# A change to a kernel

A Trainium2 kernel in raw Bass. Each change is traced through the code before it is run; then its result is given, and at the end why.

## The inputs

From the reference program:

~~~python
kernel_name = 'mk_gnn_resnorm_d1_gnn_r8_6eca3b'
~~~

The reference program's inputs, by name, type and shape:

~~~text
x: float32 [6250, 160]
src: int32 [100000]
dst: int32 [100000]
edge_attr_3: float32 [100000, 3]
edge_attr_64: float32 [100000, 64]
node_vec1: float32 [6250, 1]
L0_gnn_ln1_w0: float32 [64]
L0_gnn_ln1_b0: float32 [64]
L0_gnn_ln1_w1: float32 [32]
L0_gnn_ln2_w0: float32 [64]
L0_gnn_ln2_b0: float32 [64]
L0_gnn_ln2_w1: float32 [32]
L0_gnn_msrc_ws: float32 [64, 64]
L0_gnn_msrc_wv: float32 [32, 32]
L0_gnn_mdst_ws: float32 [64, 64]
L0_gnn_mdst_bs: float32 [64]
L0_gnn_mdst_wv: float32 [32, 32]
L0_gnn_rw1: float32 [64, 64]
L0_gnn_rb1: float32 [64]
L0_gnn_rg1: float32 [64]
L0_gnn_rbe1: float32 [64]
L0_gnn_rw2: float32 [64, 64]
L0_gnn_rb2: float32 [64]
L0_gnn_rg2: float32 [64]
L0_gnn_rbe2: float32 [64]
L0_gnn_rw3: float32 [64, 224]
L0_gnn_roff: float32 [224]
L0_gnn_lin_ws: float32 [96, 128]
L0_gnn_lin_bs: float32 [128]
L0_gnn_lin_wv: float32 [128, 32]
L0_gnn_alpha_dot: float32 [8, 8]
L0_gnn_proj_ws: float32 [64, 64]
L0_gnn_proj_bs: float32 [64]
L0_gnn_proj_wv: float32 [32, 32]
L0_gnn_f1_ws: float32 [64, 192]
L0_gnn_f1_bs: float32 [192]
L0_gnn_f1_wv: float32 [32, 64]
L0_gnn_f2_ws: float32 [128, 64]
L0_gnn_f2_bs: float32 [64]
L0_gnn_f2_wv: float32 [64, 32]
~~~

## The kernel

This version passes the check below. Parts that the changes do not touch are left out, as marked.

~~~python
import concourse.bass as bass
from concourse import mybir
from contextlib import ExitStack
F32 = mybir.dt.float32
BF16 = mybir.dt.bfloat16
I32 = mybir.dt.int32
ALU = mybir.AluOpType
ACT = mybir.ActivationFunctionType
AX = mybir.AxisListType
N, E = 6250, 100000
C0, C1 = 64, 32
CV = 3 * C1
C = C0 + CV
H = 8
M0, M1 = 128, 64
P = 125
G = 8
# ... lines 18 to 23 left out
SUMS = H + C
R_MAX, R_DST = SUMS, SUMS + H
BIG = 1e30
# ... lines 27 to 43 stand in the diff
    ap = ap.unsqueeze(axis)
    shape = list(ap.shape)
    shape[axis] = n
    return ap.broadcast_to(shape)
def build(nc, inp, out):
    ctx = ExitStack()
    with ctx:
        def sb(name, shape, dt=F32):
            return ctx.enter_context(nc.sbuf_tensor(name, shape, dt))
# ... lines 53 to 59 left out
        ones3 = sb("ones3", [3, 128], BF16)
        bias3 = sb("bias3", [3, B_END], BF16)
        ln1 = sb("ln1", [CV, 3])
        ln2 = sb("ln2", [CV, 3])
        mlp_affine = sb("mlp_affine", [128, 8])
        w_node_s = sb("w_node_s", [C0, 128])
# ... lines 66 to 75 stand in the diff
        w_f1_v = sb("w_f1_v", [CV, 192])
        w_f2_s = sb("w_f2_s", [M0, C0])
        w_f2_v = sb("w_f2_v", [CV, 2, CV])
        minus_half = sb("minus_half", [P, 16])
        idx_all = sb("idx_all", [P, GROUPS, 2 * G], I32)
        dst_all = sb("dst_all", [P, GROUPS, G])
# ... lines 82 to 85 left out
        area = sb("area", [128, AREA])
        top = [0]
        def part(parts, *dims, dt=F32, reset=False):
            if reset:
                top[0] = 0
            n = 1
            for d in dims:
                n *= d
            words = n if dt != BF16 else (n + 1) // 2
            ap = area[0:parts, top[0]:top[0] + words]
            top[0] += words
            assert top[0] <= AREA, top[0]
            if dt != F32:
                ap = ap.bitcast(dt)
            names = "abcd"[:len(dims)]
            if len(dims) > 1:
                ap = ap.rearrange(f"p ({' '.join(names)}) -> p {' '.join(names)}",
                                  **{m: d for m, d in zip(names[1:], dims[1:])})
            return ap
        K = TILES // 100
# ... lines 106 to 124 left out
        bias_row = part(1, B_END)
        bias_rest = part(1, B_END)
        bias_parts = part(1, 3, B_END, dt=BF16)
# ... lines 128 to 139 stand in the diff
        x_sum = part(P, NT)
        x_mean = part(P, NT)
# ... lines 142 to 174 left out
        dst_row = [part(P, G, P, dt=I32) for q in (0, 1)]
        dst_th = [part(G * H, P, dt=I32) for q in (0, 1)]
        idx = [part(P, 2 * G, dt=I32) for q in (0, 1)]
        dst_col = [part(P, G) for q in (0, 1)]
        rhat = [part(P, G, RDIR) for q in (0, 1)]
# ... lines 180 to 186 left out
        mlp_y = part(128, 4, P)
        h1_t = part(128, 4, P)
# ... lines 189 to 198 stand in the diff
        run_mask = part(G * H, P + 1)
        run_fwd = part(G * H, P)
# ... lines 201 to 209 stand in the diff
        last_max = part(100, K, HALF)
        chan = part(HALF, 2, TILES)
# ... lines 212 to 223 left out
        ps = [ctx.enter_context(nc.psum_tensor(f"ps{i}", [128, 512], F32)) for i in range(8)]
        PM = ps[0]
        PR, PW, PT, PL, PO = ps[1], ps[2], (ps[3], ps[4]), (ps[5], ps[6]), ps[7]
# ... lines 227 to 239 left out
        def W(name):
            return inp["L0_gnn_" + name]
        S = {}
        for name in (
            "zeroed", "weights_loaded", "weight_step", "bias_moved", "consts_made", "nat_loaded", "nat_cast",
            "cols_turned", "cols_kept", "vec_step", "vec_root", "search_step", "search_ready", "search_loaded",
            "x_loaded_0", "x_loaded_1", "norm_step", "x_var_ready", "x_rstd_ready", "x_norm_ready", "node_turned",
            "affine_ready", "node_projected", "table_ready", "stored_0", "stored_1",
# ... lines 248 to 254 stand in the diff
            "rows_ready", "rows_stored_0", "rows_stored_1",
            "last_loaded", "last_spread", "last_turned", "last_copied", "carry_step", "carry_exp_in", "carry_exp", "carry_done",
# ... lines 257 to 264 left out
        def done(h, q, lag, n, k, back=0):
            return h * (2 * n) + ((q - lag) * n + k + 1 - back)
        def turn(h, q, lag, n=16):
            return h * n + ((q - lag) // 2 + 1) * n
        def wait(eng, name, count):
            if isinstance(count, int) and count <= 0:
                return
            eng.wait_ge(S[name], count)
        def alone(eng, name, count):
            wait(eng, name, count)
            if not isinstance(count, int):
                eng.sem_inc(S["waits_passed"])
# ... lines 277 to 295 left out
            eng.drain().then_inc(S[name], 1)
            eng.wait_ge(S[name], 5)
# ... lines 298 to 304 stand in the diff
        def _(sp):
            def load(dst, src):
                sp.dma_start(dst, src, allow_slow_non_contiguous=True).then_inc(S["weights_loaded"], 16)
                loads[0] += 1
            def row(name):
                return W(name).unsqueeze(0)
# ... lines 311 to 315 left out
            for w, b, v, dst in (("ln1_w0", "ln1_b0", "ln1_w1", ln1), ("ln2_w0", "ln2_b0", "ln2_w1", ln2)):
                load(dst[0:C0, 0:1], W(w).unsqueeze(1))
                load(dst[0:C0, 1:2], W(b).unsqueeze(1))
                for d in range(3):
                    load(dst[C1 * d:C1 * (d + 1), 2:3], W(v).unsqueeze(1))
            load(w_node_s[:, 0:64], W("msrc_ws"))
            load(w_node_s[:, 64:128], W("mdst_ws"))
            for d in range(3):
# ... lines 324 to 331 stand in the diff
                         W("proj_wv").rearrange("(h k) n -> k h n", k=4)[k])
            for k in range(8):
                load(w_proj_s[8 * k:8 * k + 8, :], W("proj_ws").rearrange("(h k) n -> k h n", k=8)[k])
            for half in (0, 1):
                rows = slice(64 * half, 64 * half + 64)
                load(w_mlp[rows, 0, rows], W("rw1"))
                load(w_mlp[rows, 1, rows], W("rw2"))
                for c, v in enumerate(("rg1", "rbe1", "rg2", "rbe2")):
# ... lines 340 to 349 stand in the diff
                load(bias_row[:, B_MLP2 + 64 * t:B_MLP2 + 64 * t + 64], row("rb2"))
            for t in range(2):
                for at, lo, hi in W_ORDER:
                    load(bias_row[:, B_W + W_TILE * t + at:B_W + W_TILE * t + at + hi - lo], row("roff")[:, lo:hi])
            load(bias_row[:, B_PROJ:B_PROJ + 64], row("proj_bs"))
# ... lines 355 to 363 left out
            sp.wait_ge(S["weight_step"], WEIGHT_STEPS)
# ... lines 365 to 381 left out
            def step(h, q, live):
                if live(-1):
                    alone(sp, "es_turned", done(h, q, 1, 1, 0))
                    sp.dma_start(es_in[1 - q], es_v[h * 2 + (q + 1)]).then_inc(S[f"es_loaded_{1 - q}"], 16)
                if live(4):
                    alone(sp, "rows_ready", done(h, q, 4, G // 2, G // 2 - 1))
                    alone(sp, "max_kept", done(h, q, 4, 2, 1))
# ... lines 389 to 395 stand in the diff
                        S[f"meta_loaded_{1 - q}"], 16)
# ... lines 397 to 424 left out
        def _(pool):
# ... lines 426 to 490 left out
        def _(act):
            barrier(act, "prologue_over")
            def affine(u, w, count):
                wait(act, "node_turned" if w is ln1 else "tile_turned", count)
                nc.scalar.activation(tile_s[0:C0, u], PT[u][0:C0, 0:P], ACT.Identity, bias=w[0:C0, 1:2],
                                     scale=w[0:C0, 0:1]).then_inc(S["affine_ready" if w is ln1 else "tile_copied"], 1)
                nc.scalar.activation(tile_v[0:CV, u, 0], PT[u][0:CV, P:2 * P], ACT.Copy,
                                     scale=w[0:CV, 2:3]).then_inc(S["affine_ready" if w is ln1 else "tile_copied"], 1)
            def node_step(h, q, more):
                for t in range(NT):
                    u = (q * NT + t) % 2
                    wait(act, "node_projected", done(h, q, 0, NT, t, back=2))
# ... lines 503 to 506 left out
                    nc.scalar.copy(table[q][:, t], PL[u][0:P, 0:2 * C]).then_inc(S["table_ready"], 1)
            node_groups(act, node_step)
            barrier(act, "node_pass_over")
            def step(h, q, live):
                for j in range(G):
                    if live(0) and j == 0:
                        wait(act, "mlp_out", done(h, q, 1, 2, 0))
                        wait(act, "es_turned", done(h, q, 0, 1, 0))
                        nc.scalar.copy(es_t, PM[:, 0:4 * P].rearrange("p (a e) -> p a e", a=4)).then_inc(
                            S["es_copied"], 1)
                    if live(0) and j in (1, 4):
                        wait(act, "mlp_ss_ready", done(h, q, 0, 2, j // 4, back=1))
# ... lines 519 to 521 left out
                    if live(0) and j in (3, 6):
                        k = j // 6
                        wait(act, "mlp_h_ready", done(h, q, 0, 2, k, back=1))
                        wait(act, "mlp_turned", done(h, q, 0, 2, k))
                        turned = PM[:, 0:4 * P].rearrange("p (a e) -> p a e", a=4)
                        nc.scalar.activation(mlp_tanh, turned, ACT.Tanh, bias=mlp_affine[:, 5 + 2 * k:6 + 2 * k],
                                             scale=mlp_affine[:, 4 + 2 * k:5 + 2 * k]).then_inc(S["mlp_act_ready"], 1)
                        nc.scalar.activation(mlp_y, turned, ACT.Identity, bias=mlp_affine[:, 1 + 2 * k:2 + 2 * k],
                                             scale=mlp_affine[:, 2 * k:1 + 2 * k]).then_inc(S["mlp_act_ready"], 1)
                    lag, k = behind(j, LAG_SUM)
                    if live(lag) and k % 2 == 1:
# ... lines 533 to 535 left out
                        wait(act, "sums_ready", done(h, q, lag, G, k))
                        nc.scalar.copy(run_rows[r][:, k - 1:k + 1, 0:SUMS],
                                       PO[0:P, 0:2 * SUMS].rearrange("p (t c) -> p t c", t=2)).then_inc(
                            S["rows_ready"], 1)
                    lag, k = behind(j, LAG_T)
# ... lines 541 to 558 stand in the diff
            barrier(act, "edge_pass_over")
# ... lines 560 to 563 left out
            def last_pass(h, q, more):
                wait(act, "merge_in", done(h, q, 0, 1, 0))
                nc.scalar.activation(piece_e, piece_d, ACT.Exp).then_inc(S["merge_exp"], 1)
                for t in range(NT):
                    u = (q * NT + t) % 2
                    wait(act, "tile_turned", done(h, q, 0, 3 * NT, t))
                    wait(act, "projected", done(h, q, 0, NT, t, back=2) if t >= 2 else 0)
                    nc.scalar.copy(tile_s[0:C0, u], PT[u][0:C0, 0:P]).then_inc(S["tile_copied"], 1)
                    nc.scalar.copy(tile_v[0:CV, u, 0], PT[u][0:CV, P:2 * P]).then_inc(S["tile_copied"], 1)
                for t in range(NT):
                    u = (q * NT + t) % 2
                    wait(act, "f1_ready", done(h, q, 0, NT, t, back=2) if t >= 2 else 0)
                    affine(u, ln2, done(h, q, 0, 3 * NT, NT + t))
                    wait(act, "ff_scaled", done(h, q, 0, NT, t))
                    wait(act, "ff_ready", done(h, q, 0, 2 * NT, 2 * t + 1, back=4))
                    nc.scalar.activation(ff_t[:, u], ff_g[:, u, 0:192], ACT.Tanh, scale=0.5).then_inc(S["ff_tanh"], 1)
                for t in range(NT):
                    u = (q * NT + t) % 2
                    wait(act, "tile_turned", done(h, q, 0, 3 * NT, 2 * NT + t))
                    wait(act, "f2_ready", done(h, q, 0, NT, t, back=2) if t >= 2 else 0)
                    nc.scalar.copy(tile_s[:, u], PT[u][:, 0:P]).then_inc(S["tile_copied"], 1)
                    nc.scalar.copy(tile_v[0:CV, u], PT[u][0:CV, P:3 * P].rearrange("p (a e) -> p a e", a=2)).then_inc(
# ... lines 586 to 588 left out
        def _(pe):
            def mm(o, lhs_t, rhs, start=False, stop=False):
                return nc.tensor.matmul(o, lhs_t, rhs, start=start, stop=stop)
            def turn_tile(o, i, n):
                return nc.tensor.transpose(o, i, ident[0:n, 0:n])
            def bias(o, at, n, stop=False):
                return mm(o, ones3[:, 0:P], bias3[:, at:at + n], start=True, stop=stop)
            pe.wait_ge(S["consts_made"], 5)
            pe.wait_ge(S["nat_cast"], 2)
            for c in range(6):
                for b in range(4):
                    k = (c % 2) * 4 + b
                    nat = nat_f[:, c // 2, k] if c < 4 else spread(nat_f[:, 1, k, 0:1], 2, P)[:, 0, :]
                    turned = turn_tile(ps[c][0:P, 100 * b:100 * b + 100], nat, 100)
                turned.then_inc(S["cols_turned"], 1)
            pe.wait_ge(S["nat_loaded"], 48)
            for c in range(6):
# ... lines 606 to 608 left out
                for b in range(4):
                    turned = turn_tile(bank[0:P, 100 * b:100 * b + 100], nat_v[:, (c % 2) * 4 + b, :, c // 2], 100)
# ... lines 611 to 614 left out
            def node_step(h, q, more):
                for t in range(NT + 1):
# ... lines 617 to 622 left out
                    if t > 0:
                        u = (q * NT + t - 1) % 2
                        wait(pe, "affine_ready", done(h, q, 0, 2 * NT, 2 * t - 1))
                        wait(pe, "table_ready", done(h, q, 0, NT, t - 1, back=2))
# ... lines 627 to 631 left out
                        mm(o[:, C + C0:2 * C], tile_v[0:CV, u, 0], w_node_v[:, CV:2 * CV], stop=True).then_inc(
# ... lines 633 to 635 left out
            def mlp(h, q, k, j):
# ... lines 637 to 641 left out
                wait(pe, "mlp_n_ready", done(h, q, 0, 2, k, back=1))
# ... lines 643 to 646 left out
            def step(h, q, live):
                for j in range(G):
                    if live(0) and j == 0:
                        wait(pe, "mlp_act_ready", done(h, q, 1, 4, 3))
                        wait(pe, f"es_loaded_{q}", turn(h, q, 0))
                        for a in range(4):
                            turned = turn_tile(PM[:, P * a:P * a + P],
                                               es_in[q][:, 2 * a:2 * a + 2].rearrange("p t c -> p (t c)"), P)
                        turned.then_inc(S["es_turned"], 1)
# ... lines 656 to 659 left out
                    if live(0) and j in (3, 6):
# ... lines 661 to 666 left out
                        for a in range(4):
                            turned = turn_tile(PM[:, P * a:P * a + P],
                                               mlp_n[:, 2 * a:2 * a + 2].rearrange("p t c -> p (t c)"), P)
                        turned.then_inc(S["mlp_turned"], 1)
                    if live(1) and j % 2 == 0:
                        r = 1 - q
                        wait(pe, "prods_ready", done(h, q, 1, 2 * G, 2 * j - 1))
                        wait(pe, "mlp_h_ready", done(h, q, 1, 2, 1))
                        bias(PW[0:P, 0:2 * W_TILE], B_W, 2 * W_TILE)
                        last_mm = mm(PW[0:P, 0:2 * W_TILE], h2_t[r][:, j // 2], w3[:, :], stop=True)
                        last_mm.then_inc(S["w_ready"], 1)
# ... lines 678 to 703 stand in the diff
                        u = k % 2
# ... lines 705 to 717 stand in the diff
                    if live(2) and j == 5:
                        alone(pe, "max_ready", done(h, q, 2, 1, 0))
                        turn_tile(run_b, run_max, G * H).then_inc(S["max_turned"], 1)
# ... lines 721 to 724 left out
            for b in range(K // 4):
                for k in range(4):
                    cols = slice(100 * k, 100 * k + 100)
                    rows = last[:, 4 * b + k]
# ... lines 729 to 731 left out
                    turned = turn_tile(ps[6 + b][0:HALF, cols], spread(rows[:, R_DST:R_DST + 1], 2, HALF)[:, 0, :], 100)
                turned.then_inc(S["last_turned"], 1)
            pe.wait_ge(S["carry_done"], 1)
            for k in range(K):
                o = ps[k]
                col = scan_x.rearrange("p x (a k) -> p x k a", k=K)[:, :, k]
                turn_tile(o[0:100, 0:HALF], col[:, 0], HALF)
                turn_tile(o[0:100, HALF:SUMS], col[0:SUMS - HALF, 1], SUMS - HALF)
                turn_tile(o[0:100, R_MAX:R_MAX + H], scan_m[0:H].rearrange("p (a k) -> p k a", k=K)[:, k], H).then_inc(S["carry_turned"], 1)
            barrier(pe, "carry_over")
            def last_pass(h, q, more):
# ... lines 743 to 748 left out
                def turn_agg(t, u):
                    if t == 0:
                        wait(pe, "agg_ready", done(h, q, 0, 1, 0))
                    wait(pe, "tile_copied", done(h, q, 0, 6 * NT, 2 * t - 1, back=2))
                    turn_tile(PT[u][0:CV, P:2 * P], agg[:, t, H + C0:SUMS], P)
                    turn_tile(PT[u][0:C0, 0:P], agg[:, t, H:H + C0], P).then_inc(S["tile_turned"], 1)
                def project(t, u):
# ... lines 756 to 760 left out
                    mm(o[:, C0:C], tile_v[0:CV, u, 0], w_proj_v[:, :], stop=True).then_inc(S["projected"], 1)
                def turn_norm(t, u):
# ... lines 763 to 765 left out
                    wait(pe, "tile_copied", done(h, q, 0, 6 * NT, 2 * NT + 2 * t - 1, back=2))
                    turn_tile(PT[u][0:CV, P:2 * P], x_norm[0][:, t, C0:C], P)
                    turn_tile(PT[u][0:C0, 0:P], x_norm[0][:, t, 0:C0], P).then_inc(S["tile_turned"], 1)
# ... lines 769 to 799 left out
        def _(dve):
# ... lines 801 to 803 left out
                def link(ins):
                    count[0] += 1
                    ins.then_inc(S[name], 1)
                    dve.wait_ge(S[name], count[0])
# ... lines 808 to 816 left out
            for c in range(4):
                dve.wait_ge(S["cols_turned"], c + 1)
                at = c * 4
# ... lines 820 to 842 left out
            v.tensor_tensor(rh[:, :, 0:3], flat, spread(vec_inv, 2, 3), ALU.mult).then_inc(S["vec_step"], 1)
# ... lines 844 to 848 left out
            with dve.Fori(0, NODE_GROUPS) as i:
                links = [0]
                def search(ins):
                    links[0] += 1
                    ins.then_inc(S["search_step"], 1)
                    dve.wait_ge(S["search_step"], i * SEARCH_STEPS + links[0])
# ... lines 855 to 867 left out
            dve.wait_ge(S["weights_loaded"], 16 * LOADS)
# ... lines 869 to 877 left out
            link(v.tensor_scalar(w_f2_v[:, :, :], w_f2_v[:, :, :], 0.5, None, ALU.mult))
            link(v.tensor_scalar(mlp_affine[:, 4:8], mlp_affine[:, 0:4], 0.5, None, ALU.mult))
            mlp_bias = bias_row[:, B_MLP1:B_W].rearrange("p (l t c) -> p l t c", l=2, t=G)
            link(v.tensor_reduce(bias_mean, mlp_bias, AX.X, ALU.add))
# ... lines 882 to 900 stand in the diff
            link(v.tensor_tensor(bias_row, bias_rest, bias_parts[:, 1], ALU.subtract))
            link(v.tensor_copy(bias_parts[:, 2], bias_row))
# ... lines 903 to 920 left out
            def node_step(h, q, more):
                links = [0]
                def link(ins):
                    links[0] += 1
                    ins.then_inc(S["norm_step"], 1)
                    dve.wait_ge(S["norm_step"], h * (2 * NORM_STEPS) + (q * NORM_STEPS + links[0]))
# ... lines 927 to 930 left out
                assert links[0] == NORM_STEPS, links[0]
            node_groups(dve, node_step)
# ... lines 933 to 940 stand in the diff
                    p = j // 2
# ... lines 942 to 946 left out
                    if j == 0 and live(1):
# ... lines 948 to 953 stand in the diff
                    r = 1 - q
                    pair = slice(2 * p, 2 * p + 2)
                    mv = feat[:, :, C0:C]
                    if ea and j % 2 == 0:
                        if p == 0:
                            wait(dve, f"gathered_{r}", turn(h, q, 1, 16 * 2 * G))
                        wait(dve, "prods_ready", done(h, q, 1, 2 * G, 4 * p - 1))
                        wait(dve, "dots_in", done(h, q, 1, G // 2, p - 1))
# ... lines 962 to 974 stand in the diff
                            wait(dve, "rhat_ready", done(h, q, 1, 1, 0))
                        wait(dve, "sum_ready", done(h, q, 1, G // 2, p))
                        wait(dve, "dots_ready", done(h, q, 1, G // 2, p - 1))
# ... lines 978 to 1033 stand in the diff
                        wait(dve, "mlp_var_ready", done(h, q, 0, 2, k, back=1))
                        wait(dve, "mlp_squared", done(h, q, 0, 2, k))
                        v.tensor_reduce(mlp_ss, mlp_sq, AX.X, ALU.add).then_inc(S["mlp_ss_ready"], 1)
                        wait(dve, "mlp_rstd_ready", done(h, q, 0, 2, k, back=1))
# ... lines 1038 to 1040 left out
                    if live(0) and j in (2, 5):
                        k = j // 5
                        wait(dve, "mlp_turned", done(h, q, 0, 2, k, back=1))
# ... lines 1044 to 1046 left out
                    if live(0) and j in (3, 6):
# ... lines 1048 to 1051 left out
                        else:
                            wait(dve, "w_ready", done(h, q, 2, G // 2, G // 2 - 1))
# ... lines 1054 to 1060 stand in the diff
                        wait(dve, f"meta_loaded_{q}", turn(h, q, 2, 32))
                        v.tensor_tensor(run_ne[:, 0:P - 1], dst_th[q][:, 1:P], dst_th[q][:, 0:P - 1],
# ... lines 1063 to 1078 left out
                    if live(2) and j == 6:
                        wait(dve, "prob_ready", done(h, q, 3, 1, 0))
                        wait(dve, "max_turned", done(h, q, 2, 1, 0))
                        back = run_b.rearrange("p (t h) -> p t h", t=G)
                        v.tensor_tensor(logit_d, logit[q], back, ALU.subtract).then_inc(S["logit_d_ready"], 1)
                        wait(dve, f"rows_stored_{q}", turn(h, q, 4))
                        v.tensor_copy(run_rows[q][:, :, R_MAX:R_MAX + H], back).then_inc(S["max_kept"], 1)
                        wait(dve, "cols_ready", done(h, q, 2, 1, 0))
# ... lines 1087 to 1095 stand in the diff
            link = chain("carry_step")
            def by_tile(ap):
                return ap.rearrange("p (a k) -> p a k", k=K)
            dve.wait_ge(S["last_loaded"], 16)
            v.tensor_copy(last_max.rearrange("p t (k h) -> p t k h", h=H),
                          spread(last[:, :, R_MAX:R_MAX + H], 2, HALF // H)).then_inc(S["last_spread"], 1)
# ... lines 1102 to 1141 left out
            def last_pass(h, q, more):
                links = [0]
                def link(ins):
                    links[0] += 1
                    ins.then_inc(S["last_step"], 1)
                    dve.wait_ge(S["last_step"], h * (2 * LAST_STEPS) + (q * LAST_STEPS + links[0]))
# ... lines 1148 to 1234 left out
~~~

## The check

Each version is built for the chip and then run in the instruction-level simulator with its race detector on. The run must end, and the outputs must be finite and agree with the reference within bounds. A version can fail by a data race, a semaphore race, a deadlock, NaN or inf, wrong values, a read of memory that it has not written, or a refusal by the build. The simulator fills memory that was never written with NaN and refuses most reads of bytes that still belong to an earlier tile. The race detector takes semaphore waits and drains, with what follows from them, as order. Queue order serves between TensorE's matmuls and transposes, except in the row-tile case below; on another engine it does not order a compute instruction's write after an earlier compute instruction's read, whatever the distance. It also counts as data races, when nothing orders them, two engines on one PSUM bank and 32-partition quadrant, reads included; two matmuls from different row tiles of one tiling mode into one bank and quadrant; and two Pool instructions in which different Q7 cores both read or both write the same 16 partitions, the cores being counted from each operand's start partition. A wait on an engine's compute instruction covers its earlier compute instructions. Most reads of SBUF or PSUM bytes last written under another tensor's name are refused, padding included.

## Change 1, to the kernel above

~~~diff
--- before.py
+++ after.py
@@ -27,17 +27,25 @@
 EPS = 1e-5
 SQ3 = 3.0 ** 0.5
 SQ2 = 2.0 ** 0.5
-B_NODE, B_MLP1, B_MLP2, B_W, B_LIN, B_PROJ, B_F1, B_F2, B_END = 0, 320, 832, 1344, 1792, 2208, 2368, 2560, 2720
+B_NODE, B_MLP1, B_MLP2, B_W, B_PROJ, B_F1, B_F2, B_END = 0, 320, 832, 1344, 1792, 1952, 2144, 2304
 W_TILE = 224
-PROD = 352
-LIN = 416
+PROD = 4 * 128
+ONE, REST = C0 + C1, 128
+LIN = 328
+LIN_S = 200
 MSG = LIN - 64
-PAY = SUMS + 3 * CV
+PAY = SUMS + CV
 RDIR = 7
 LAG_T, LAG_LIN, LAG_ATT, LAG_PAY, LAG_SUM = 2, 3, 4, 16, 17
 W_ORDER = ((0, 0, 64), (64, 160, 192), (96, 64, 128), (160, 128, 160), (192, 192, 224))
 PIECES = 16 * 2 * NT
-LOADS, WEIGHT_STEPS, SEARCH_STEPS, NORM_STEPS, LAST_STEPS = 109, 31, 12, 9, 25
+LOADS, WEIGHT_STEPS, SEARCH_STEPS, NORM_STEPS, LAST_STEPS = 112, 32, 12, 9, 25
+REST_BLOCKS = ((0, 0, C0, CV, SQ3),) + tuple(
+    (C0 + C1 * b, lo, lo + C1, C1 * d, factor)
+    for b, (lo, d, factor) in enumerate(
+        [(C0, d, 1.0) for d in range(3)]
+        + [(C0 + C1, (d + 2) % 3, SQ3 / SQ2) for d in range(3)]
+        + [(C0 + C1, (d + 1) % 3, SQ3 / SQ2) for d in range(3)]))
 CARRY_ROWS = 2 + 8
 PEEL, LOOP_END, STEPS = 6, GROUPS - 2, GROUPS + 4
 def spread(ap, axis, n):
@@ -66,10 +74,8 @@
         w_node_v = sb("w_node_v", [CV, 192])
         w_mlp = sb("w_mlp", [128, 2, 128])
         w3 = sb("w3", [128, 2 * W_TILE])
-        w_lin = sb("w_lin", [CV, 192])
-        w_a = sb("w_a", [C0, C1])
-        w_b = sb("w_b", [CV, CV])
-        w_c = sb("w_c", [CV, CV])
+        w_lin = sb("w_lin", [128, LIN_S])
+        w_rest = sb("w_rest", [128, 3, 128])
         w_proj_s = sb("w_proj_s", [C0, C0])
         w_proj_v = sb("w_proj_v", [CV, CV])
         w_f1_s = sb("w_f1_s", [C0, 192])
@@ -128,12 +134,9 @@
         bias_mean = part(1, 2, G)
         mlp_mean = part(128, 2)
         w3_raw = part(128, 2 * W_TILE)
-        lin_raw = part(CV, 128)
-        adot = part(CV, 64)
-        linv_a = part(C0, C1)
-        linv_b = part(CV, CV)
-        linv_c = part(CV, CV)
-        lin_b_raw = part(1, 128)
+        lin_raw = part(CV + 1, 128)
+        adot = part(CV + 1, 64)
+        raw_rest = part(128, 3, C1)
         x_in = [part(P, NT, C, reset=(q == 0)) for q in (0, 1)]
         x_sq = part(P, NT, C)
         x_norm = [part(P, NT, C) for q in (0, 1)]
@@ -189,10 +192,11 @@
         h2_t = [part(128, 4, P) for q in (0, 1)]
         feat = part(P, 2, C + C1)
         dot_in = part(P, 2, CV)
+        prod_u = part(P, 2, CV)
         prod = [part(P, 2, PROD) for q in (0, 1)]
-        prod_t = [part(CV, 4, P) for q in (0, 1)]
-        att_tanh = [part(P, 64) for q in (0, 1)]
-        att_u = [part(P, 64) for q in (0, 1)]
+        prod_t = [part(128, 4, P) for q in (0, 1)]
+        att_tanh = [part(P, 2, 64) for q in (0, 1)]
+        att_u = part(P, 2, 64)
         msg = [part(P, G, MSG) for q in (0, 1)]
         logit = [part(P, G, H) for q in (0, 1)]
         run_ne = part(G * H, P)
@@ -201,9 +205,9 @@
         run_max = part(G * H, P)
         logit_d = part(P, G, H)
         prob = [part(P, G, H) for q in (0, 1)]
-        prob_r = [part(P, G, RDIR, H) for q in (0, 1)]
-        eq = [part(P, P) for q in (0, 1)]
-        pay = [part(P, PAY) for q in (0, 1)]
+        prob_r = [part(P, G, 3, H) for q in (0, 1)]
+        eq = [part(P, 2, P) for q in (0, 1)]
+        pay = [part(P, 2, PAY) for q in (0, 1)]
         run_rows = [part(P, G, ROW) for q in (0, 1)]
         HALF = 88
         last = part(100, K, ROW, reset=True)
@@ -248,7 +252,7 @@
             "es_loaded_0", "es_loaded_1", "meta_loaded_0", "meta_loaded_1", "gathered_0", "gathered_1",
             "idx_ready", "rhat_ready", "es_turned", "es_copied", "mlp_out", "mlp_squared", "mlp_ss_ready",
             "mlp_var_ready", "mlp_rstd_ready", "mlp_n_ready", "mlp_turned", "mlp_act_ready", "mlp_h_ready",
-            "edge_consts", "sum_ready", "dots_in", "dots_ready", "w_ready", "prods_ready", "prods_turned",
+            "edge_consts", "sum_ready", "dots_in", "dots_ready", "w_ready", "cross_in", "prods_ready", "prods_turned",
             "prods_copied", "lin_ready", "att_tanh_ready", "msg_ready", "att_u_ready", "logits_ready",
             "cols_ready", "run_ne_ready", "mask_ready", "logits_turned", "fwd_ready", "max_ready", "max_turned",
             "max_kept", "logit_d_ready", "prob_ready", "prob_r_ready", "eq_ready", "pay_ready", "sums_ready",
@@ -298,7 +302,7 @@
         def one(g):
             return bass.ds(g, 1)
         loads = [0]
-        ZERO_TILES = (w_mlp[:, :, :], w3_raw, w_node_v[:, :], linv_b, linv_c, w_proj_v[:, :], w_f1_v[:, :], w_f2_v[:, :, :], bias_row)
+        ZERO_TILES = (w_mlp[:, :, :], w3_raw, w_node_v[:, :], w_lin[:, :], w_rest[:, :, :], w_proj_v[:, :], w_f1_v[:, :], w_f2_v[:, :, :], bias_row)
         ZEROED = len(ZERO_TILES) + 1
         block = ctx.enter_context(nc.Block())
         @block.sync
@@ -324,8 +328,6 @@
                 rows = slice(C1 * d, C1 * (d + 1))
                 load(w_node_v[rows, C1 * d:C1 * (d + 1)], W("msrc_wv"))
                 load(w_node_v[rows, CV + C1 * d:CV + C1 * (d + 1)], W("mdst_wv"))
-                load(linv_b[rows, C1 * d:C1 * (d + 1)], W("lin_wv")[64:96, :])
-                load(linv_c[rows, C1 * d:C1 * (d + 1)], W("lin_wv")[96:128, :])
                 load(w_f1_v[rows, M1 * d:M1 * (d + 1)], W("f1_wv"))
                 for k in range(4):
                     load(w_proj_v[C1 * d + 8 * k:C1 * d + 8 * k + 8, C1 * d:C1 * (d + 1)],
@@ -340,10 +342,11 @@
                     load(mlp_affine[rows, c:c + 1], W(v).unsqueeze(1))
                 for at, lo, hi in W_ORDER:
                     load(w3_raw[rows, W_TILE * half + at:W_TILE * half + at + hi - lo], W("rw3")[:, lo:hi])
-            load(lin_raw, W("lin_ws"))
-            load(adot, W("alpha_dot").rearrange("(x h) k -> x (h k)", x=1).broadcast_to([CV, 64]))
-            load(linv_a, W("lin_wv")[0:64, :])
-            load(lin_b_raw, row("lin_bs"))
+            load(lin_raw[0:CV], W("lin_ws"))
+            load(adot, W("alpha_dot").rearrange("(x h) k -> x (h k)", x=1).broadcast_to([CV + 1, 64]))
+            for at, lo, hi, _, _ in REST_BLOCKS:
+                load(raw_rest[at % 128:at % 128 + hi - lo, at // 128], W("lin_wv")[lo:hi, :])
+            load(lin_raw[CV:CV + 1, :], row("lin_bs"))
             load(bias_row[:, B_NODE + C:B_NODE + C + 64], row("mdst_bs"))
             for t in range(G):
                 load(bias_row[:, B_MLP1 + 64 * t:B_MLP1 + 64 * t + 64], row("rb1"))
@@ -389,7 +392,7 @@
                     sp.dma_start(runs_v[h * 2 + (q - 4)], run_rows[q]).then_inc(S[f"rows_stored_{q}"], 16)
                 if live(1):
                     alone(sp, "run_ne_ready", done(h, q, 3, 1, 0))
-                    alone(sp, "eq_ready", done(h, q, 3, G, G - 1))
+                    alone(sp, "eq_ready", done(h, q, 3, G // 2, G // 2 - 1))
                     sp.dma_start(dst_row[1 - q], dst_row_v[h * 2 + (q - 1)].broadcast_to([P, G * P])
                                  .rearrange("p (t e) -> p t e", t=G)).then_inc(S[f"meta_loaded_{1 - q}"], 16)
                     sp.dma_start(dst_th[1 - q], dst_th_v[h * 2 + (q - 1)].broadcast_to([G, H, P])).then_inc(
@@ -541,18 +544,18 @@
                     if live(lag):
                         wait(act, "lin_ready", done(h, q, lag, G, k, back=2))
                         wait(act, "prods_turned", done(h, q, lag, G, k))
-                        nc.scalar.copy(prod_t[k % 2], PT[k % 2][0:CV, 0:4 * P].rearrange("p (a e) -> p a e", a=4)
+                        nc.scalar.copy(prod_t[k % 2], PT[k % 2][:, 0:4 * P].rearrange("p (a e) -> p a e", a=4)
                                        ).then_inc(S["prods_copied"], 1)
                     lag, k = behind(j, LAG_LIN)
                     if live(lag):
-                        wait(act, "att_u_ready", done(h, q, lag, G, k, back=2))
+                        wait(act, "att_u_ready", done(h, q, lag, G // 2, k // 2, back=2))
                         wait(act, "lin_ready", done(h, q, lag, G, k))
-                        nc.scalar.activation(att_tanh[k % 2], PL[k % 2][0:P, 0:64], ACT.Tanh, scale=0.5).then_inc(
+                        nc.scalar.activation(att_tanh[k // 2 % 2][:, k % 2], PL[k % 2][0:P, 0:64], ACT.Tanh, scale=0.5).then_inc(
                             S["att_tanh_ready"], 1)
-                        wait(act, "pay_ready", done(h, q, lag + 2, 5 * G, 5 * k + 4))
+                        wait(act, "pay_ready", done(h, q, lag + 2, G, 2 * (k // 2) + 1))
                         nc.scalar.copy(msg[(q - lag) % 2][:, k], PL[k % 2][0:P, 64:LIN]).then_inc(S["msg_ready"], 1)
                     if live(2) and j == 6:
-                        wait(act, "pay_ready", done(h, q, 4, 5 * G, 5 * G - 1))
+                        wait(act, "pay_ready", done(h, q, 4, G, G - 1))
                         wait(act, "logit_d_ready", done(h, q, 2, 1, 0))
                         nc.scalar.activation(prob[q], logit_d, ACT.Exp).then_inc(S["prob_ready"], 1)
             steps(act, step)
@@ -678,26 +681,22 @@
                     lag, k = behind(j, LAG_SUM)
                     if live(lag):
                         u = k % 2
-                        wait(pe, "eq_ready", done(h, q, lag, G, k))
-                        wait(pe, "pay_ready", done(h, q, lag, 5 * G, 5 * k + 4))
+                        r = k // 2 % 2
+                        wait(pe, "eq_ready", done(h, q, lag, G // 2, k // 2))
+                        wait(pe, "pay_ready", done(h, q, lag, G, 2 * (k // 2) + 1))
                         if u == 0:
                             wait(pe, "rows_ready", done(h, q, lag, G // 2, k // 2 - 1))
                         o = PO[0:P, SUMS * u:SUMS * (u + 1)]
-                        v = o[:, SUMS - CV:SUMS]
-                        a, plus, minus = (pay[u][:, SUMS + CV * n:SUMS + CV * (n + 1)] for n in range(3))
-                        mm(o, eq[u], pay[u][:, 0:SUMS], start=True)
-                        mm(v, eq[u], a)
-                        mm(v[:, 0:2 * C1], eq[u], plus[:, C1:CV])
-                        mm(v[:, 2 * C1:CV], eq[u], plus[:, 0:C1])
-                        mm(v[:, C1:CV], eq[u], minus[:, 0:2 * C1])
-                        mm(v[:, 0:C1], eq[u], minus[:, 2 * C1:CV], stop=True).then_inc(S["sums_ready"], 1)
+                        mm(o, eq[r][:, u], pay[r][:, u, 0:SUMS], start=True)
+                        mm(o[:, SUMS - CV:SUMS], eq[r][:, u], pay[r][:, u, SUMS:PAY], stop=True).then_inc(
+                            S["sums_ready"], 1)
                     lag, k = behind(j, LAG_T)
                     if live(lag):
                         wait(pe, "prods_ready", done(h, q, lag, 2 * G, 4 * (k // 2) + 3))
                         wait(pe, "prods_copied", done(h, q, lag, G, k, back=2))
-                        for a, lo in enumerate((0, 96, 160, 256)):
-                            turned = turn_tile(PT[k % 2][0:CV, P * a:P * a + P],
-                                               prod[(k // 2) % 2][:, k % 2, lo:lo + CV], P)
+                        for a in range(4):
+                            turned = turn_tile(PT[k % 2][:, P * a:P * a + P],
+                                               prod[(k // 2) % 2][:, k % 2, 128 * a:128 * a + 128], P)
                         turned.then_inc(S["prods_turned"], 1)
                     lag, k = behind(j, LAG_LIN)
                     if live(lag):
@@ -705,13 +704,12 @@
                         wait(pe, "prods_copied", done(h, q, lag, G, k))
                         wait(pe, "msg_ready", done(h, q, lag, G, k, back=2))
                         o = PL[u][0:P, :]
-                        bias(o[:, 0:LIN], B_LIN, LIN)
-                        mm(o[:, 0:192], prod_t[u][:, 0], w_lin[:, :])
-                        mm(o[:, 192:288], prod_t[u][:, 2], w_b[:, :])
-                        mm(o[:, 288:320], prod_t[u][0:C0, 1], w_a[:, :])
-                        mm(o[:, 320:416], prod_t[u][:, 3], w_c[:, :], stop=True).then_inc(S["lin_ready"], 1)
+                        mm(o[:, 0:LIN_S], prod_t[u][:, 0], w_lin[:, :], start=True)
+                        mm(o[:, LIN_S:LIN], prod_t[u][:, 1], w_rest[:, 0])
+                        mm(o[:, LIN_S:LIN], prod_t[u][:, 2], w_rest[:, 1])
+                        mm(o[:, LIN_S:LIN], prod_t[u][:, 3], w_rest[:, 2], stop=True).then_inc(S["lin_ready"], 1)
                     if live(2) and j == 4:
-                        wait(pe, "logits_ready", done(h, q, 2, G, G - 1))
+                        wait(pe, "logits_ready", done(h, q, 2, G // 2, G // 2 - 1))
                         wait(pe, "logit_d_ready", done(h, q, 3, 1, 0))
                         alone(pe, "max_kept", done(h, q, 3, 2, 1))
                         turn_tile(run_t, logit[q].rearrange("p t h -> p (t h)"), P).then_inc(S["logits_turned"], 1)
@@ -882,19 +880,16 @@
             link(v.tensor_scalar(bias_mean, bias_mean, 1.0 / 64, None, ALU.mult))
             for l in (0, 1):
                 link(v.tensor_tensor(mlp_bias[:, l], mlp_bias[:, l], spread(bias_mean[:, l], 2, 64), ALU.subtract))
-            lin_bias = bias_row[:, B_LIN:B_LIN + LIN]
-            for o, raw, dot in ((w_lin[:, :], lin_raw, adot), (lin_bias, lin_b_raw, adot[0:1, :])):
-                link(v.tensor_copy(o[:, 0:64], raw[:, 0:64]))
-                link(v.scalar_tensor_tensor(o[:, 64:128], raw[:, 0:64], 0.4, dot, ALU.mult, ALU.mult))
-                link(v.tensor_copy(o[:, 128:192].rearrange("p (k h) -> p k h", k=8),
-                                   raw[:, 64:128].rearrange("p (h k) -> p k h", h=H)))
-            link(v.tensor_scalar(w_a[:, :].rearrange("p (k h) -> p k h", k=4),
-                                 linv_a.rearrange("p (h k) -> p k h", h=H), SQ3, None, ALU.mult))
-            for o, raw, factor in ((w_b, linv_b, 1.0), (w_c, linv_c, SQ3 / SQ2)):
-                for d in range(3):
-                    link(v.tensor_scalar(o[:, C1 * d:C1 * (d + 1)].rearrange("p (k h) -> p k h", k=4),
-                                         raw[:, C1 * d:C1 * (d + 1)].rearrange("p (h k) -> p k h", h=H),
-                                         factor, None, ALU.mult))
+            link(v.tensor_copy(w_lin[0:CV + 1, 0:64], lin_raw[:, 0:64]))
+            link(v.scalar_tensor_tensor(w_lin[0:CV + 1, 64:128], lin_raw[:, 0:64], 0.4, adot, ALU.mult, ALU.mult))
+            link(v.memset(w_lin[ONE:ONE + 1, 128:128 + H], 1.0))
+            link(v.tensor_copy(w_lin[0:CV + 1, 128 + H:LIN_S].rearrange("p (k h) -> p k h", k=8),
+                               lin_raw[:, 64:128].rearrange("p (h k) -> p k h", h=H)))
+            for at, lo, hi, col, factor in REST_BLOCKS:
+                rows = slice(at % 128, at % 128 + hi - lo)
+                link(v.tensor_scalar(w_rest[rows, at // 128, col:col + C1].rearrange("p (k h) -> p k h", k=4),
+                                     raw_rest[rows, at // 128].rearrange("p (h k) -> p k h", h=H),
+                                     factor, None, ALU.mult))
             link(v.tensor_copy(bias_parts[:, 0], bias_row))
             link(v.tensor_tensor(bias_rest, bias_row, bias_parts[:, 0], ALU.subtract))
             link(v.tensor_copy(bias_parts[:, 1], bias_rest))
@@ -933,8 +928,13 @@
             barrier(dve, "node_pass_over")
             v.memset(run_mask, -BIG).then_inc(S["edge_consts"], 1)
             for q in (0, 1):
+                v.memset(prod[q], 0.0).then_inc(S["edge_consts"], 1)
+            for q in (0, 1):
                 v.memset(run_rows[q], 0.0).then_inc(S["edge_consts"], 1)
-            dve.wait_ge(S["edge_consts"], 3)
+            dve.wait_ge(S["edge_consts"], 5)
+            for q in (0, 1):
+                v.memset(prod[q][:, :, ONE:ONE + 1], 1.0).then_inc(S["edge_consts"], 1)
+            dve.wait_ge(S["edge_consts"], 7)
             v.tensor_copy(idx[0], idx_all[:, 0, :]).then_inc(S["idx_ready"], 1)
             def step(h, q, live):
                 for j in range(G):
@@ -948,6 +948,7 @@
                         r = 1 - q
                         wait(dve, "prob_r_ready", done(h, q, 3, 1, 0))
                         wait(dve, "dots_in", done(h, q, 3, G // 2, G // 2 - 1))
+                        wait(dve, "prods_ready", done(h, q, 3, 2 * G, 2 * G - 1))
                         v.tensor_copy(rhat[r], rhat_all[:, one(h * 2 + (q - 1))].rearrange(
                             "p x t c -> p (x t) c")).then_inc(S["rhat_ready"], 1)
                     ea = live(1)
@@ -962,13 +963,15 @@
                         v.tensor_tensor(feat[:, :, 0:C], got_s[r][:, pair], got_d[r][:, pair], ALU.add).then_inc(
                             S["sum_ready"], 1)
                     plag, pk = behind(j, LAG_PAY)
-                    pr, pu = (q - plag) % 2, pk % 2
-                    if live(plag):
+                    pr, pu = (q - plag) % 2, pk // 2 % 2
+                    paying = live(plag) and pk % 2 == 0
+                    pays = slice(pk, pk + 2)
+                    if paying:
                         if pk == 0:
                             wait(dve, f"meta_loaded_{pr}", turn(h, q, plag, 32))
                             wait(dve, "cols_ready", done(h, q, plag, 1, 0))
-                        wait(dve, "sums_ready", done(h, q, plag, G, pk, back=2))
-                        v.tensor_scalar(eq[pu], dst_row[pr][:, pk], dst_col[pr][:, pk:pk + 1], None,
+                        wait(dve, "sums_ready", done(h, q, plag, G, pk + 1, back=4))
+                        v.tensor_tensor(eq[pu], dst_row[pr][:, pays], spread(dst_col[pr][:, pays], 2, P),
                                         ALU.is_equal).then_inc(S["eq_ready"], 1)
                     if ea and j % 2 == 0:
                         if p == 0:
@@ -978,56 +981,62 @@
                         v.tensor_tensor(dot_in.rearrange("p t (d u) -> p t d u", d=3),
                                         mv.rearrange("p t (d u) -> p t d u", d=3),
                                         spread(rhat[r][:, pair, 0:3], 3, C1), ALU.mult).then_inc(S["dots_in"], 1)
-                    if live(plag):
-                        m = msg[pr][:, pk, 64:MSG]
+                    if paying:
                         if pk == 0:
                             wait(dve, "prob_r_ready", done(h, q, plag, 1, 0))
                             wait(dve, "prob_ready", done(h, q, plag, 1, 0))
-                        wait(dve, "msg_ready", done(h, q, plag, G, pk))
-                        v.tensor_tensor(pay[pu][:, H:SUMS].rearrange("p (k h) -> p k h", h=H),
-                                        m[:, 0:C].rearrange("p (k h) -> p k h", h=H),
-                                        spread(prob[pr][:, pk], 1, C // H), ALU.mult).then_inc(S["pay_ready"], 1)
-                        v.tensor_copy(pay[pu][:, 0:H], prob[pr][:, pk]).then_inc(S["pay_ready"], 1)
+                        wait(dve, "msg_ready", done(h, q, plag, G, pk + 1))
+                        v.tensor_tensor(pay[pu][:, :, 0:SUMS].rearrange("p t (k h) -> p t k h", h=H),
+                                        msg[pr][:, pays, 64:64 + SUMS].rearrange("p t (k h) -> p t k h", h=H),
+                                        spread(prob[pr][:, pays], 2, SUMS // H), ALU.mult).then_inc(S["pay_ready"], 1)
                     if ea and j % 2 == 0:
                         wait(dve, "dots_in", done(h, q, 1, G // 2, p))
                         v.tensor_reduce(feat[:, :, C:C + C1], dot_in.rearrange("p t (d u) -> p t u d", d=3), AX.X,
                                         ALU.add).then_inc(S["dots_ready"], 1)
+                    if paying:
+                        a = msg[pr][:, pays, 64 + SUMS:MSG].rearrange("p t (k h) -> p t k h", h=H)
+                        v.tensor_tensor(pay[pu][:, :, SUMS:PAY].rearrange("p t (d k h) -> p t d k h", d=3, h=H),
+                                        spread(a, 2, 3), spread(prob_r[pr][:, pays], 3, C1 // H),
+                                        ALU.mult).then_inc(S["pay_ready"], 1)
                     if ea and j % 2 == 1:
                         w = PW[0:P, 0:2 * W_TILE].rearrange("p (t c) -> p t c", t=2)
                         o = prod[p % 2]
+                        by_d = mv.rearrange("p t (d u) -> p t d u", d=3)
                         wait(dve, "dots_ready", done(h, q, 1, G // 2, p))
                         wait(dve, "prods_turned", done(h, q, 1, G, 2 * p + 1, back=4))
                         wait(dve, "w_ready", done(h, q, 1, G // 2, p))
-                        v.tensor_tensor(o[:, :, 0:192].rearrange("p t (a c) -> p t a c", a=2)[:, :, :, 0:C0],
-                                        w[:, :, 0:192].rearrange("p t (a c) -> p t a c", a=2)[:, :, :, 0:C0],
-                                        spread(feat[:, :, 0:C0], 2, 2), ALU.mult).then_inc(S["prods_ready"], 1)
-                        v.tensor_tensor(o[:, :, 64:96], w[:, :, 64:96], feat[:, :, C:C + C1], ALU.mult).then_inc(
+                        v.tensor_tensor(prod_u.rearrange("p t (d u) -> p t d u", d=3),
+                                        spread(w[:, :, 192:192 + C1], 2, 3), by_d, ALU.mult).then_inc(
+                            S["cross_in"], 1)
+                        v.tensor_tensor(
+                            o[:, :, 0:2 * REST].rearrange("p t (a c) -> p t a c", a=2)[:, :, :, 0:C0],
+                            w[:, :, 0:192].rearrange("p t (a c) -> p t a c", a=2)[:, :, :, 0:C0],
+                            spread(feat[:, :, 0:C0], 2, 2), ALU.mult).then_inc(S["prods_ready"], 1)
+                        v.tensor_tensor(o[:, :, C0:ONE], w[:, :, 64:96], feat[:, :, C:C + C1], ALU.mult).then_inc(
                             S["prods_ready"], 1)
-                        for at, lo in ((160, 160), (256, 192)):
-                            v.tensor_tensor(o[:, :, at:at + CV].rearrange("p t (d u) -> p t d u", d=3),
-                                            spread(w[:, :, lo:lo + C1], 2, 3),
-                                            mv.rearrange("p t (d u) -> p t d u", d=3), ALU.mult).then_inc(
-                                S["prods_ready"], 1)
+                        v.tensor_tensor(o[:, :, REST + C0:REST + C].rearrange("p t (d u) -> p t d u", d=3),
+                                        spread(w[:, :, 160:160 + C1], 2, 3), by_d, ALU.mult).then_inc(
+                            S["prods_ready"], 1)
+                        wait(dve, "cross_in", done(h, q, 1, G // 2, p))
+                        v.tensor_tensor(
+                            o[:, :, REST + C:REST + C + 2 * CV].rearrange("p t (x d u) -> p t x d u", x=2, d=3),
+                            spread(prod_u.rearrange("p t (d u) -> p t d u", d=3), 2, 2),
+                            spread(rhat[r][:, pair, 1:7].rearrange("p t (x d) -> p t x d", x=2), 4, C1),
+                            ALU.mult).then_inc(S["prods_ready"], 1)
                     lag, k = behind(j, LAG_ATT)
-                    if live(lag):
-                        wait(dve, "logits_ready", done(h, q, lag, G, k, back=2))
+                    if live(lag) and k % 2 == 1:
+                        wait(dve, "logits_ready", done(h, q, lag, G // 2, k // 2, back=1))
                         wait(dve, "att_tanh_ready", done(h, q, lag, G, k))
                         wait(dve, "msg_ready", done(h, q, lag, G, k))
-                        v.scalar_tensor_tensor(att_u[k % 2], att_tanh[k % 2], 1.5, msg[(q - lag) % 2][:, k, 0:64],
+                        v.scalar_tensor_tensor(att_u, att_tanh[k // 2 % 2], 1.5,
+                                               msg[(q - lag) % 2][:, k - 1:k + 1, 0:64],
                                                ALU.add, ALU.mult).then_inc(S["att_u_ready"], 1)
-                    if live(plag):
-                        a = m[:, C:C + C1].rearrange("p (k h) -> p k h", h=H)
-                        c_ = m[:, C + C1:C + C1 + CV].rearrange("p (d k h) -> p d k h", d=3, h=H)
-                        for n, (src_, lo) in enumerate(((spread(a, 1, 3), 0), (c_, 1), (c_, 4))):
-                            v.tensor_tensor(
-                                pay[pu][:, SUMS + CV * n:SUMS + CV * (n + 1)].rearrange("p (d k h) -> p d k h", d=3, h=H),
-                                src_, spread(prob_r[pr][:, pk, lo:lo + 3], 2, 4), ALU.mult).then_inc(S["pay_ready"], 1)
-                    if live(lag):
-                        wait(dve, "att_u_ready", done(h, q, lag, G, k))
-                        if k == 0:
+                        wait(dve, "att_u_ready", done(h, q, lag, G // 2, k // 2))
+                        if k == 1:
                             wait(dve, "logit_d_ready", done(h, q, lag + 2, 1, 0))
                             wait(dve, "logits_turned", done(h, q, lag + 2, 1, 0))
-                        v.tensor_reduce(logit[(q - lag) % 2][:, k], att_u[k % 2].rearrange("p (h k) -> p h k", h=H),
+                        v.tensor_reduce(logit[(q - lag) % 2][:, k - 1:k + 1],
+                                        att_u.rearrange("p t (h k) -> p t h k", h=H),
                                         AX.X, ALU.add).then_inc(S["logits_ready"], 1)
                     if live(0) and j in (1, 4):
                         k = j // 4
@@ -1054,7 +1063,7 @@
                         v.scalar_tensor_tensor((h1_t, h2_t[q])[k], mlp_tanh, 1.0, mlp_y, ALU.add, ALU.mult).then_inc(
                             S["mlp_h_ready"], 1)
                     if live(2) and j == 3:
-                        wait(dve, "eq_ready", done(h, q, 4, G, G - 1))
+                        wait(dve, "eq_ready", done(h, q, 4, G // 2, G // 2 - 1))
                         v.tensor_copy(dst_col[q], dst_all[:, one(h * 2 + (q - 2))].rearrange("p x t -> p (x t)")
                                       ).then_inc(S["cols_ready"], 1)
                         wait(dve, "mask_ready", done(h, q, 3, 1, 0))
@@ -1087,9 +1096,9 @@
                         v.tensor_copy(run_rows[q][:, :, R_DST:R_DST + 1], dst_col[q].unsqueeze(2)).then_inc(
                             S["max_kept"], 1)
                     if live(2) and j == 7:
-                        wait(dve, "pay_ready", done(h, q, 4, 5 * G, 5 * G - 1))
+                        wait(dve, "pay_ready", done(h, q, 4, G, G - 1))
                         wait(dve, "prob_ready", done(h, q, 2, 1, 0))
-                        v.tensor_tensor(prob_r[q], spread(prob[q], 2, RDIR), spread(rhat[q], 3, H), ALU.mult).then_inc(
+                        v.tensor_tensor(prob_r[q], spread(prob[q], 2, 3), spread(rhat[q][:, :, 0:3], 3, H), ALU.mult).then_inc(
                             S["prob_r_ready"], 1)
             steps(dve, step)
             barrier(dve, "edge_pass_over")
~~~

### Trace

1. Diff, in order.
- Constants: `B_LIN` goes; `PROD=512`, `LIN=328`, `LIN_S=200`, `MSG=264`, `PAY=264`, `LOADS=112`, `WEIGHT_STEPS=32`, new `REST_BLOCKS`.
- Weights: `w_lin` [128,200], `w_rest` [128,3,128], `lin_raw` and `adot` with 97 rows, `raw_rest`.
- Area: `prod_u` is new; `prod`, `prod_t`, `att_*`, `msg`, `prob_r`, `eq`, `pay` are resized.
- Semaphore `cross_in` is new; `ZERO_TILES` and the loads change.
- ACT: the `prod_t` copy takes 128 rows; waits on att and pay are re-counted.
- PE: two sum matmuls, 128-wide transposes, four lin matmuls without a bias matmul.
- DVE prologue, `prod` memsets, paired eq/pay/att, the rhat product before the linear layer, a three-wide `prob_r`.

2. Counts. Loads: six `linv_b`/`linv_c` and one `linv_a` go, ten blocks arrive, and the bias row stays one load: 109-7+10=112. Links: 6+1+6=13 become 4+10=14, so 31 becomes 32. `ZERO_TILES` holds nine before and after. Bias offsets: 1792+160=1952, +192=2144, +160=2304. All close.

3. Space. Edge area in words: +192 `prod_u`, +640 `prod`, +128 `att_tanh`, 0 `att_u`, -1408 `msg`, -512 `prob_r`, +250 `eq`, +144 `pay`: -566. The prologue part also shrinks. Permanent words rise by 168 (672 B), while `bias3` loses 416 bf16 (832 B). No pressure.

4. Are the unused rows defined? `w_lin` and `w_rest` are in `ZERO_TILES`. The wait on the zeroing is in left-out lines, but the DVE writes follow `weights_loaded` at 16*LOADS, and loads into other zeroed tiles need that same ordering. `prod[q]` gets a whole memset, a wait at 5 (1+2+2), then ones in column 96, then a wait at 7. Columns 97:128 and 480:512 are therefore zero. `raw_rest` rows 96:128 of block 2 are unloaded and unread, since the last block, at=320, uses rows 64:96.

5. Layout. `prod` columns 0:64 and 64:96 meet `lin_ws` rows 0:96, and column 96 meets the bias row. `w_lin[96,128:136]=1` yields eight ones, so `msg[64:72]` times prob gives prob, replacing the copy. `msg` 72:136 is scalar, 136:232 vector, 232:264 the `SQ3` part, and 64+SUMS=232 agrees.
Rest rows: at 0 takes w 96:160 times feat; 64..160 takes w 160:192 times mv; 160..352 takes `prod_u` times rhat 1:4, then 4:7. The old plus block d went to output (d+2)%3 (`plus[:, C1:CV]` into columns 0:64), and minus block d to (d+1)%3. The new columns agree. rhat and prob are per-edge factors, so multiplying by rhat before the linear map gives the same sum.

6. PSUM. `mm(o[:, 0:LIN_S], ..., start=True)` covers columns 0:200 only. Does 200:328 add to stale data? The Trainium skill's PSUM page says the first flagged matmul clears the bits of the whole 2 KiB bank in the quadrants written. Output 0:P touches all four, so the next matmul overwrites 200:328 and the last two add. In PO, the u=1 start clears bits of u=0 only after that group has ended. Transposes fill 4*125=500 columns of PT. Contractions are 128 or 125 rows, with no differing row tiles.

7. Operand legality. The cross product has four free dims (t,x,d,u). The skill's scalar operand page calls the tensor-tensor layout three 3-D patterns. Output merges to (t,192); `prod_u` to (t, x step 0, 96); rhat to (t, 6, u step 0). Each fits three. The second pay product: output (t,96); `a` (t, d step 0, 32); `prob_r` has t step 24=3*8, so (td=6, k step 0, h). It fits too, if equal-stride dims are merged, which no printed line shows. `eq` mixes int32 and fp32 inputs; VectorE converts integers to fp32, and ids to 6250 are exact. Each product has at most one PSUM input. Start partitions are 0, 32, 64 or 96, with paired inputs alike.

8. `prod_u` reuse. Its write at j=2p+1 must follow pair p-1's cross read. At j=2p the DVE waits `prods_ready` at `done(h, q, 1, 2 * G, 4 * p - 1)`, that is 4p in the step, and pair p-1's fourth increment is the cross. p=0 counts the whole prior step. RAW closes with `cross_in` at p+1. The same wait protects feat. The `prod` buffer waits for 2p-2 transposes, exactly through pair p-2.
PW rewriting on PE needs 4p, after the `cross_in` read of the earlier pair.

9. rhat has a new late reader. The rewrite of `rhat[r]` for tile q-1 now waits `prods_ready` lag 3 at 16, `dots_in` lag 3 and `prob_r_ready` lag 3, all tile q-3. It closes.

10. Paying. `pk=j`, tile q-3, even j only. `sums_ready` needs pk+2-4=pk-2: for pk=4, two sums, the pair that used slot 0; for pk=0 the count reaches into the previous tile, leaving its last pair in slot 1. `eq_ready` rises 4 and `pay_ready` 8 per step. PE for k waits 2*(k//2)+2, both products. k=0 runs at PE j=1, after DVE j=0; k=7 waits 8. ACT's msg overwrite for k uses the same pair count from two tiles earlier, and the attention read of that msg precedes pay on DVE. `prob`, `prob_r`, `dst_col` and `dst_row` waits use the last value under the new counts.

11. Attention. k=1 falls at j=5 and k=7 at j=3 of the next step. `att_tanh` slots alternate by pair; ACT's count k//2-1 frees pair k//2-2. Single `att_u` waits for k//2 earlier reductions, all previous pairs. The logit guard moved to k==1, the first write. PE's wait for four `logits_ready` at j=4 follows DVE j=3. No cycle.

12. `run_t` and `run_b` placement and some of the waits around them are in left-out lines. SUMS and W_TILE are unchanged, and nothing printed shows a new clash; the PT copy now also covers quadrant 3, still guarded by `prods_turned` and `prods_copied`.

13. No fault is found. The riskiest new access is the cross product reading `prod_u` and rhat; it is closed by `wait(dve, "cross_in", done(h, q, 1, G // 2, p))` and the added lag-3 `prods_ready` wait. The residual risk is the build's view of four free dims. The forecast is a pass.

Verdict before the run: it passes the check (chance of passing: 77 in 100).

### Result

The version passed the check.

## Why change 1 passed

A near version failed with a data race:

~~~text
RaceCondition: Single-core race (core 0)
READ(area) without proper synchronization with prior op WRITE(area) which is DVE instruction #196, but this READ is only synchronized with DVE instructions through #195. The current op is SDMA packets on HWDGE queue of SP (qSPDynamicHW) engines 0,1,2,3,4,5,6,7,8,9,10,11,12,13,14,15 (#117 on engine 0).
Prior Instruction I-6679 : DVE TensorCopy wait:S[weight_step]>=31 out=[dt.bfloat16@area_set+46484:[[68000, 1], [1, 2304]]] in=[dt.float32@area_set+16330:[[34000, 1], [1, 2304]]]  update:S[weight_step]++1
[cut]
~~~

From that version to this one:

~~~diff
--- before.py
+++ after.py
@@ -40,5 +40,5 @@
 W_ORDER = ((0, 0, 64), (64, 160, 192), (96, 64, 128), (160, 128, 160), (192, 192, 224))
 PIECES = 16 * 2 * NT
-LOADS, WEIGHT_STEPS, SEARCH_STEPS, NORM_STEPS, LAST_STEPS = 112, 31, 12, 9, 25
+LOADS, WEIGHT_STEPS, SEARCH_STEPS, NORM_STEPS, LAST_STEPS = 112, 32, 12, 9, 25
 REST_BLOCKS = ((0, 0, C0, CV, SQ3),) + tuple(
     (C0 + C1 * b, lo, lo + C1, C1 * d, factor)
~~~

One place that breaks easily is the count of the DVE weight chain. The old block made 6 copies and products for `w_lin` and `lin_bias`, 1 for `w_a` and 6 for `w_b` and `w_c`: 13 links. The new block makes 4 plus one per entry of `REST_BLOCKS`, 1+9=10: 14 links. So `WEIGHT_STEPS` must rise from 31 to 32, as it does. `sp.wait_ge(S["weight_step"], WEIGHT_STEPS)` then covers the final `link(v.tensor_copy(bias_parts[:, 2], bias_row))`.

The near version differs only in that number. Its message names that very copy. With `bias_row` at word 16330, `bias_parts` begins at 16330+2*2304=20938 words, which is bf16 element 41876. Adding 2*2304 gives 46484, the printed output offset. The copy itself follows `S[weight_step]>=31` and raises the count to 32. SP, released at 31, was ordered only through DVE #195, while the copy is #196. The reading DMA is likely the move of the bias parts into `bias3`; its line is left out. The deciding rule, that an engine's wait covers only what the awaited count reaches, comes from the code and the message.

The other new reuse is also guarded: `prod_u` by the `4 * p - 1` wait on `prods_ready`, and `rhat` by the added lag-3 wait.

The trace in hindsight. The forecast was right. Step 2 decided the risk that the near run exposes: its 13 and 14 links give 32. Steps 8 to 11 close the buffer reuse on recount. 

The pass settles step 7's doubt about four free dims for the build and simulator; a chip is not run. Step 4's zeroing order rested on left-out waits. Steps 10 and 11 took the lag mapping from `behind`, whose body is left out. Step 12 left the `run_t` and `run_b` banks open for the same reason. The pass shows no fault there in the simulator. Step 13 named the cross product as riskiest; the near run shows that the step count was exposed too.

To carry over. When a rewrite changes how many chained instructions raise a semaphore, recount the links and check that the constant another engine waits for reaches the last write it reads.
